# Rebalancing how the row-max matmuls of the full attention are spread over the half-image slots, with a reordered first load of keys and corner tables

A Trainium2 kernel in raw Bass, reviewed for correctness before it was run.

## The reference

~~~python
import numpy as np
import jax
import jax.numpy as jnp
def _softmax(x, axis=-1):
    return jax.nn.softmax(x, axis=axis)
def _gelu(x):
    return jax.nn.gelu(x, approximate=True)
def _silu(x):
    return jax.nn.silu(x)
def _sigmoid(x):
    return jax.nn.sigmoid(x)
def _layernorm(x, axis=-1, eps=1e-5):
    m = jnp.mean(x, axis=axis, keepdims=True)
    v = jnp.var(x, axis=axis, keepdims=True)
    return (x - m) / jnp.sqrt(v + eps)
def _scatter_add(tgt, idx, src, axis=0):
    return tgt.at[idx].add(src)
def _segment_sum(src, seg, n):
    return jax.ops.segment_sum(src, seg, n)
kernel_name = 'mk_vit_tower_d1_tok_img256_03ee64'
def setup_inputs(seed: int = 0):
    np.random.seed(seed)
    _w = jnp.asarray
    def _rec_inputs():
        import jax
        import jax.numpy as jnp
        _rk = jax.random.key(seed)
        x = (-0.000209053 + 0.999977 * jax.random.normal(jax.random.fold_in(_rk, 1), (4, 256, 56, 56), jnp.float32))
        return x
    x = _rec_inputs()
    def _L0_tok_setup():
        import jax, jax.numpy as jnp
        import numpy as np
        B, EMB, HT, WD = (32, 256, 56, 56)
        NH, WS, SHIFTED = (8, 4, True)
        def _rel_indices(ws):
            coords = np.array([[i, j] for i in range(ws) for j in range(ws)])
            rel = coords[None, :, :] - coords[:, None, :] + ws - 1
            return jnp.asarray(rel)
        def _shift_masks(ws):
            m = np.zeros((ws * ws, ws * ws), np.float32)
            s = ws * (ws // 2)
            m[-s:, :-s] = -np.inf
            m[:-s, -s:] = -np.inf
            col = m.reshape(ws, ws, ws, ws).transpose(1, 0, 3, 2).reshape(ws * ws, ws * ws)
            return (jnp.asarray(m), jnp.asarray(col))
        key = jax.random.key(seed)
        ks = jax.random.split(key, 6)
        x = jax.random.normal(ks[0], (B, EMB, HT, WD), jnp.float32)
        s = 1.0 / np.sqrt(EMB)
        w1 = jax.random.uniform(ks[1], (3 * EMB, EMB), jnp.float32, -s, s)
        b1 = jax.random.uniform(ks[2], (3 * EMB,), jnp.float32, -s, s)
        w2 = jax.random.uniform(ks[3], (EMB, EMB), jnp.float32, -s, s)
        b2 = jax.random.uniform(ks[4], (EMB,), jnp.float32, -s, s)
        pos_emb = jax.random.normal(ks[5], (2 * WS - 1, 2 * WS - 1), jnp.float32)
        return {'x': x, 'w1': w1, 'b1': b1, 'w2': w2, 'b2': b2, 'pos_emb': pos_emb}
    _L0_tok_all = _L0_tok_setup()
    _L0_tok_in = {k: v for k, v in _L0_tok_all.items() if k in ('w1', 'b1', 'w2', 'b2', 'pos_emb', )}
    del _L0_tok_all
    def _L0_attn_setup():
        import jax, jax.numpy as jnp
        import numpy as np
        B, N, C, H = (4096, 64, 256, 8)
        key = jax.random.key(seed)
        ks = jax.random.split(key, 6)
        return {'x': jax.random.normal(ks[0], (B, N, C), dtype=jnp.float32), 'qkv_w': jax.random.normal(ks[1], (C, 3 * C), dtype=jnp.float32) * 0.02, 'qkv_b': jax.random.normal(ks[2], (3 * C,), dtype=jnp.float32) * 0.02, 'proj_w': jax.random.normal(ks[3], (C, C), dtype=jnp.float32) * 0.02, 'proj_b': jax.random.normal(ks[4], (C,), dtype=jnp.float32) * 0.02, 'rpb_table': jax.random.normal(ks[5], (2 * N - 1, H), dtype=jnp.float32) * 0.02}
    _L0_attn_all = _L0_attn_setup()
    _L0_attn_in = {k: v for k, v in _L0_attn_all.items() if k in ('qkv_w', 'qkv_b', 'proj_w', 'proj_b', 'rpb_table', )}
    del _L0_attn_all
    def _L0_ffn_setup():
        import jax, jax.numpy as jnp
        import numpy as np
        B, S, D = (8, 4096, 256)
        H = 4 * D
        CAPACITY = 0.5
        key = jax.random.key(seed)
        ks = jax.random.split(key, 6)
        x = jax.random.normal(ks[0], (B, S, D), dtype=jnp.float32)
        attention_mask = jnp.zeros((B, 1, 1, S), dtype=jnp.float32)
        wr = jax.random.normal(ks[1], (D, 1), dtype=jnp.float32) * 0.02
        br = jnp.zeros((1,), dtype=jnp.float32)
        w1 = jax.random.normal(ks[2], (D, H), dtype=jnp.float32) * 0.02
        b1 = jnp.zeros((H,), dtype=jnp.float32)
        w2 = jax.random.normal(ks[3], (H, D), dtype=jnp.float32) * 0.02
        b2 = jnp.zeros((D,), dtype=jnp.float32)
        return {'x': x, 'attention_mask': attention_mask, 'wr': wr, 'br': br, 'w1': w1, 'b1': b1, 'w2': w2, 'b2': b2}
    _L0_ffn_all = _L0_ffn_setup()
    _L0_ffn_in = {k: v for k, v in _L0_ffn_all.items() if k in ('attention_mask', 'wr', 'br', 'w1', 'b1', 'w2', 'b2', )}
    del _L0_ffn_all
    return {
        "x": x,
        "L0_tok_w1": _L0_tok_in["w1"],
        "L0_tok_b1": _L0_tok_in["b1"],
        "L0_tok_w2": _L0_tok_in["w2"],
        "L0_tok_b2": _L0_tok_in["b2"],
        "L0_tok_pos_emb": _L0_tok_in["pos_emb"],
        "L0_attn_qkv_w": _L0_attn_in["qkv_w"],
        "L0_attn_qkv_b": _L0_attn_in["qkv_b"],
        "L0_attn_proj_w": _L0_attn_in["proj_w"],
        "L0_attn_proj_b": _L0_attn_in["proj_b"],
        "L0_attn_rpb_table": _L0_attn_in["rpb_table"],
        "L0_ffn_attention_mask": _L0_ffn_in["attention_mask"],
        "L0_ffn_wr": _L0_ffn_in["wr"],
        "L0_ffn_br": _L0_ffn_in["br"],
        "L0_ffn_w1": _L0_ffn_in["w1"],
        "L0_ffn_b1": _L0_ffn_in["b1"],
        "L0_ffn_w2": _L0_ffn_in["w2"],
        "L0_ffn_b2": _L0_ffn_in["b2"],
    }
def reference(x, L0_tok_w1, L0_tok_b1, L0_tok_w2, L0_tok_b2, L0_tok_pos_emb, L0_attn_qkv_w, L0_attn_qkv_b, L0_attn_proj_w, L0_attn_proj_b, L0_attn_rpb_table, L0_ffn_attention_mask, L0_ffn_wr, L0_ffn_br, L0_ffn_w1, L0_ffn_b1, L0_ffn_w2, L0_ffn_b2):
    import jax
    import jax.numpy as jnp
    def _L0_tok_ref(x, w1, b1, w2, b2, pos_emb):
        import jax, jax.numpy as jnp
        import numpy as np
        B, EMB, HT, WD = (32, 256, 56, 56)
        NH, WS, SHIFTED = (8, 4, True)
        def _rel_indices(ws):
            coords = np.array([[i, j] for i in range(ws) for j in range(ws)])
            rel = coords[None, :, :] - coords[:, None, :] + ws - 1
            return jnp.asarray(rel)
        def _shift_masks(ws):
            m = np.zeros((ws * ws, ws * ws), np.float32)
            s = ws * (ws // 2)
            m[-s:, :-s] = -np.inf
            m[:-s, -s:] = -np.inf
            col = m.reshape(ws, ws, ws, ws).transpose(1, 0, 3, 2).reshape(ws * ws, ws * ws)
            return (jnp.asarray(m), jnp.asarray(col))
        b, c, ht, wd = x.shape
        ws, nh = (WS, NH)
        e = c // nh
        xt = x.reshape(b, c, ht * wd).transpose(0, 2, 1)
        qkv = xt @ w1.T + b1
        qkv = qkv.reshape(b, ht, wd, c, 3)
        if SHIFTED:
            qkv = jnp.roll(qkv, (-ws // 2, -ws // 2), axis=(1, 2))
        Wh, Ww = (ht // ws, wd // ws)
        qkv = qkv.reshape(b, Wh, ws, Ww, ws, e, nh, 3)
        qkv = qkv.transpose(0, 6, 1, 3, 2, 4, 5, 7).reshape(b, nh, Wh, Ww, ws * ws, e, 3)
        Q, K, V = (qkv[..., 0], qkv[..., 1], qkv[..., 2])
        scale = jnp.sqrt(jnp.float32(c / nh))
        wei = jnp.einsum('bhijpe,bhijqe->bhijpq', Q, K) / scale
        rel = _rel_indices(ws)
        wei = wei + pos_emb[rel[..., 0], rel[..., 1]]
        if SHIFTED:
            row_mask, col_mask = _shift_masks(ws)
            wei = wei.at[:, :, -1, :].add(row_mask)
            wei = wei.at[:, :, :, -1].add(col_mask)
        attn = jax.nn.softmax(wei, axis=-1)
        out = jnp.einsum('bhijpq,bhijqe->bhijpe', attn, V)
        out = out.reshape(b, nh, Wh, Ww, ws, ws, e)
        out = out.transpose(0, 2, 4, 3, 5, 1, 6).reshape(b, ht, wd, nh * e)
        out = out.reshape(b, ht * wd, c)
        return out @ w2.T + b2
    def _L0_attn_ref(x, qkv_w, qkv_b, proj_w, proj_b, rpb_table):
        import jax, jax.numpy as jnp
        import numpy as np
        B, N, C, H = (4096, 64, 256, 8)
        Bw, Nw, Cd = x.shape
        nh = rpb_table.shape[1]
        dh = Cd // nh
        scale = dh ** (-0.5)
        qkv = (x @ qkv_w + qkv_b).reshape(Bw, Nw, 3, nh, dh)
        q, k, v = (qkv[:, :, 0], qkv[:, :, 1], qkv[:, :, 2])
        attn = jnp.einsum('bnhd,bmhd->bhnm', q * scale, k)
        coords = jnp.arange(Nw)
        rel_idx = coords[:, None] - coords[None, :] + (Nw - 1)
        bias = jnp.transpose(rpb_table[rel_idx], (2, 0, 1))
        attn = jax.nn.softmax(attn + bias[None], axis=-1)
        out = jnp.einsum('bhnm,bmhd->bnhd', attn, v).reshape(Bw, Nw, Cd)
        return out @ proj_w + proj_b
    def _L0_ffn_ref(x, attention_mask, wr, br, w1, b1, w2, b2):
        import jax, jax.numpy as jnp
        import numpy as np
        B, S, D = (8, 4096, 256)
        H = 4 * D
        CAPACITY = 0.5
        b, s, d = x.shape
        weights = (jnp.einsum('bsd,do->bso', x, wr) + br)[..., 0]
        k = max(1, int(CAPACITY * s))
        kk = k - 1 if k > 1 else 1
        _, idx = jax.lax.top_k(weights, k)
        sel_idx = idx[:, :kk]
        sel = jnp.take_along_axis(x, sel_idx[:, :, None], axis=1)
        h = jax.nn.gelu(jnp.einsum('bkd,dh->bkh', sel, w1) + b1)
        y = jnp.einsum('bkh,hd->bkd', h, w2) + b2
        w_sel = jnp.take_along_axis(weights, sel_idx, axis=1)
        y = y * w_sel[..., None]
        batch_idx = jnp.arange(b)[:, None]
        processed = jnp.zeros_like(x).at[batch_idx, sel_idx].set(y)
        return processed + x
    h = _L0_tok_ref(x, L0_tok_w1, L0_tok_b1, L0_tok_w2, L0_tok_b2, L0_tok_pos_emb)
    h = h + _L0_attn_ref(_layernorm(h, axis=-1), L0_attn_qkv_w, L0_attn_qkv_b, L0_attn_proj_w, L0_attn_proj_b, L0_attn_rpb_table)
    h = h + _L0_ffn_ref(_layernorm(h, axis=-1), L0_ffn_attention_mask, L0_ffn_wr, L0_ffn_br, L0_ffn_w1, L0_ffn_b1, L0_ffn_w2, L0_ffn_b2)
    return h
_drawn_inputs = setup_inputs
def setup_inputs(seed=0):
    import zlib
    import numpy as np
    out = dict(_drawn_inputs(seed))
    spreads = {'L0_ffn_b1': (0.0, 0.8), 'L0_ffn_b2': (0.0, 0.341)}
    factors = {'L0_attn_rpb_table': 200.0}
    for name, (base, spread) in spreads.items():
        noise = np.random.default_rng([zlib.crc32(name.encode()), seed]).standard_normal(out[name].shape)
        drawn = base * np.exp(spread * noise) if base else spread * noise
        out[name] = jnp.asarray(drawn.astype(out[name].dtype))
    for name, factor in factors.items():
        out[name] = (out[name] * factor).astype(out[name].dtype)
    return out
~~~

## The kernel before

This version passed the check below.

Parts that the change does not touch are left out, as marked.

~~~python
from contextlib import ExitStack
import concourse.bass as bass
from concourse import mybir
ALU = mybir.AluOpType
ACT = mybir.ActivationFunctionType
AX = mybir.AxisListType
F32 = mybir.dt.float32
I32 = mybir.dt.int32
U32 = mybir.dt.uint32
F32R = mybir.dt.float32r
B = 4
C = 256
CT = C // 128
SIDE = 56
N = SIDE * SIDE
NH = 8
DH = C // NH
WS = 4
GROUP = SIDE // 2 * WS
UNIT = 2 * GROUP
UNITS = B * N // UNIT
HALFROW = SIDE // 2
CH = 448
CHUNKS = B * N // CH
PER_IMAGE = N // CH
QT = 112
NQ = CH // QT
G = 2
HG = NH // G
FIRST = 64
KT = 1 + (N - FIRST) // 128
SLOTS = 5
STACK = 3 * DH
HID = 4 * C
HT = HID // 128
KEEP = max(1, N // 2) - 1
REL = 127
NEG = -1.0e30
EPS = 1e-5
def view(dram, offset, dims):
    return bass.AP(dram.tensor, offset, dims)
ONE = 1
# ... lines 43 to 50 left out
def setup_tables(nc, d):
    with ExitStack() as ctx:
        sb = lambda n, s, t=F32: ctx.enter_context(nc.sbuf_tensor(n, s, t))
        sem = lambda n: ctx.enter_context(nc.semaphore(n))
# ... lines 55 to 127 left out
def windows_and_qkv(nc, d):
    with ExitStack() as ctx:
        sb = lambda n, s, t=F32: ctx.enter_context(nc.sbuf_tensor(n, s, t))
        ps = lambda n, s: ctx.enter_context(nc.psum_tensor(n, s, F32))
        sems = []
        def sem(name):
            sems.append(ctx.enter_context(nc.semaphore(name)))
# ... lines 135 to 189 left out
        SCALE = 1.0 / float(DH) ** 0.5
        QK = 2 * CT
        ROUNDS = UNITS // 2
# ... lines 193 to 543 left out
                dve.wait_ge(stats_ready, ONE + NQ * (m + 1))
                nc.vector.tensor_tensor(both[:, :, :], stats[:, :, 1:3], stats[:, :, 4:6], ALU.add).then_inc(mv_ready, 1)
                nc.vector.tensor_tensor(apart[:, :], stats[:, :, 1], stats[:, :, 4], ALU.subtract).then_inc(mv_ready, 1)
                dve.wait_ge(mv_ready, ONE + 5 * m + 2)
                nc.vector.tensor_scalar(mean[:, :], both[:, :, 0], 0.5, None, ALU.mult).then_inc(mv_ready, 1)
                nc.vector.tensor_scalar(within[:, :], both[:, :, 1], 1.0 / C, EPS, ALU.mult,
                                        ALU.add).then_inc(mv_ready, 1)
                nc.vector.scalar_tensor_tensor(out=between[:, :], in0=apart[:, :], scalar=0.25, in1=apart[:, :],
                                               op0=ALU.mult, op1=ALU.mult).then_inc(mv_ready, 1)
                dve.wait_ge(mv_ready, ONE + 5 * (m + 1))
                nc.vector.tensor_tensor(veps[:, :], within[:, :], between[:, :], ALU.add).then_inc(veps_ready, 1)
            def offset(m):
                dve.wait_ge(rstd_ready, ONE + m + 1)
                nc.vector.scalar_tensor_tensor(out=off[:, :], in0=mean[:, :], scalar=-1.0, in1=rstd[:, :],
                                               op0=ALU.mult, op1=ALU.mult).then_inc(off_ready, 1)
            def high(m, job):
                dve.wait_ge(full_ready, ONE + QK * m + job + 1)
                dve.wait_ge(lo_ready, ONE + QK * m + job - job % 2)
                dve.wait_ge(parts_out[job % 2], ONE + 32 * (QK // 2 * m + job // 2))
                nc.vector.tensor_copy(hi[job % 2][:, :], full[job % 2][:, :]).then_inc(hi_ready, 1)
            def keep_v2(m, a, bank):
                if a == 0:
                    dve.wait_ge(v2_out, ONE + 16 * m)
                dve.wait_ge(v2_ready, ONE + 2 * m + a + 1)
                nc.vector.tensor_tensor(v2[:, 2 * a:2 * a + 2, :].rearrange("p r c -> p (r c)"), bank[0:QT, :],
                                        bias_v2[:, :, :].rearrange("p r c -> p (r c)"), ALU.add).then_inc(v2_kept, 1)
            third = ps_t[:, 1, :]
            bank = [ps_q[:, i, :] for i in range(2)]
            def one(m, units, norm, project, last=False):
                n, before = 2 * m, m - 2
                if units:
                    logits(n, 0, 1)
                if project:
                    high(before, 0)
                if norm:
                    keep_h(m - 1, 0, bank[1])
                if units:
                    keep_v(n + 1, 1, 1)
                if norm:
                    keep_h(m - 1, 1, third)
                if units:
                    outputs(n, 0, 0)
                if norm:
                    moments(m - 1)
                if project:
                    high(before, 1)
                if units:
                    logits(n + 1, 1, 0)
                    outputs(n, 0, 1)
                    n = n + 1
                    logits(n, 1, 1)
                if norm:
                    offset(m - 1)
                if project:
                    high(before, 2)
                    high(before, 3)
                if units and not last:
                    keep_v(n + 1, 0, 0)
                if project:
                    keep_v2(before, 0, third)
                if units:
                    outputs(n, 1, 0)
                if project:
                    keep_v2(before, 1, bank[1])
                if units:
                    if not last:
                        logits(n + 1, 0, 0)
                    outputs(n, 1, 1)
            nc.vector.tensor_scalar(bias_col2[:, 0:CT], bias_col2[:, 0:CT], SCALE, None, ALU.mult).then_inc(scaled, 1)
            keep_v(0, 0, 0)
            logits(0, 0, 0)
            rounds(dve, one)
        @block.scalar
        def _(act):
            act.wait_ge(consts_in, ONE + 16 * (8 + 2 * CT))
            act.wait_ge(scaled, ONE + 1)
            def keep_qk(n, u, pair, at):
                if pair == 0:
                    act.wait_ge(s_ready, ONE + 2 * (n - u))
                act.wait_ge(qk_ready, ONE + 2 * n + pair + 1)
                for k in range(2):
                    job = 2 * pair + k
                    nc.scalar.activation(qk[u][:, job, :], ps_q[:, at, k * UNIT:(k + 1) * UNIT], ACT.Identity,
                                         bias=bias_col[:, job:job + 1]).then_inc(qk_kept, 1)
            def exps(n, half):
                k = 2 * n + half
                act.wait_ge(shifted, ONE + k + 1)
                nc.scalar.activation(prob[half][:, :, :], logit[half][:, :, :], ACT.Exp).then_inc(prob_ready, 1)
            def keep_t(n, half):
                k = 2 * n + half
                act.wait_ge(t_ready, ONE + k + 1)
                nc.scalar.activation(probT[half][:, :, :].rearrange("p (a h) k -> p a (h k)", a=2),
                                     ps_t[0:GROUP, :, 0:4 * GROUP], ACT.Copy).then_inc(t_kept, 1)
            def keep_sums(n, half):
                k = 2 * n + half
                act.wait_ge(o_ready, ONE + k + 1)
                act.wait_ge(normalized, ONE + k - half)
                nc.scalar.activation(sums[half][:, :], ps_t[:, 0, 0:2 * CT * GROUP], ACT.Copy).then_inc(o_kept, 1)
            def keep(m, job, bank):
                act.wait_ge(q_ready, ONE + QK * m + job + 1)
                act.wait_ge(lo_ready, ONE + QK * m + job - job % 2)
                nc.scalar.activation(full[job % 2][:, :], bank[:, 0:CH], ACT.Identity, bias=bias_col2[:, job:job + 1],
                                     scale=SCALE if job < CT else 1.0).then_inc(full_ready, 1)
            def norm_rows(m):
                act.wait_ge(off_ready, ONE + m + 1)
                act.wait_ge(xT_ready, ONE + CT * m)
                for r in range(NQ):
                    nc.scalar.activation(xn[:, r, :], h1[:, r, :], ACT.Identity, bias=off[:, r:r + 1],
                                         scale=rstd[:, r:r + 1]).then_inc(xn_ready, 1)
            def keep_xT(m):
                act.wait_ge(v2_ready, ONE + 2 * m)
                for c in range(CT):
                    act.wait_ge(xT_ready, ONE + CT * m + c + 1)
                    nc.scalar.activation(xnT[:, c, :], ps_q[:, c, 0:CH], ACT.Copy).then_inc(xT_kept, 1)
            third = ps_t[:, 1, :]
            bank = [ps_q[:, i, :] for i in range(2)]
            def one(m, units, norm, project, last=False):
                n, before = 2 * m, m - 2
                if project:
                    keep(before, 0, third)
                if units:
                    keep_qk(n + 1, 1, 0, 0)
                    keep_qk(n + 1, 1, 1, 0)
                    keep_t(n, 0)
                    exps(n, 1)
                    keep_sums(n, 0)
                    keep_t(n, 1)
                if project:
                    keep(before, 1, bank[0])
                if units:
                    keep_sums(n, 1)
                    exps(n + 1, 0)
                    n = n + 1
                if project:
                    keep(before, 2, third)
                if units and not last:
                    keep_qk(n + 1, 0, 0, 1)
                if project:
                    keep(before, 3, bank[0])
                if units:
                    if not last:
                        keep_qk(n + 1, 0, 1, 1)
                    keep_t(n, 0)
                if norm:
                    norm_rows(m - 1)
                if units:
                    exps(n, 1)
                    keep_sums(n, 0)
                    keep_t(n, 1)
                if norm:
                    keep_xT(m - 1)
                if units:
                    keep_sums(n, 1)
                    if not last:
                        exps(n + 1, 0)
            keep_qk(0, 0, 0, 0)
            keep_qk(0, 0, 1, 1)
            exps(0, 0)
            rounds(act, one)
BLK = 128
AHEAD = 5 * BLK
PHASES = B * G
GROUP_BLOCKS = [range(-(-7 * s // 2), -(-7 * (s + 1) // 2)) for s in range(PER_IMAGE)]
TILE_BLOCK = [7 * s // 2 for s in range(PER_IMAGE)]
MAX_EACH = HG * PER_IMAGE
SPILLS = [10, 22, 10, 22, 10, 22, 16]
TURN_AFTER = 3
SUM_TILES = [(1, 2, 3, 4)] + [(t, t + 1, t + 2) for t in range(5, 23, 3)] + [(23, 24)]
def max_entries():
    entries, ends = [], []
    for s, blocks in enumerate(GROUP_BLOCKS):
        entries += [("max", s, blocks[0], j, c) for j in range(HG) for c in range(PER_IMAGE)]
        for p in range(2):
            entries += [("max", s, r, j, c) for r in blocks[1:] for j in (2 * p, 2 * p + 1) for c in range(PER_IMAGE)]
            entries.append(("turn", s, p))
    for e in [e for e in entries if e[0] == "turn"]:
        at = entries.index(e)
        entries.remove(e)
        entries.insert(min(len(entries), at + TURN_AFTER), e)
    maxes, need = 0, [MAX_EACH * (blocks[-1] + 1) + spill for blocks, spill in zip(GROUP_BLOCKS, SPILLS)]
    need[-1] -= SPILLS[-1]
    for n, e in enumerate(entries):
        maxes += e[0] == "max"
        if maxes == need[len(ends)] and (n + 1 == len(entries) or entries[n + 1][0] == "max"):
            ends.append(n + 1)
    begins = [SPILLS[-1]] + ends[:-1]
    slots = [[(e, 0) for e in range(a, z)] for a, z in zip(begins, ends)]
    slots[-1] += [(e, 1) for e in range(SPILLS[-1])]
    return entries, slots
def full_attention(nc, d):
    with ExitStack() as ctx:
        sb = lambda n, s, t=F32: ctx.enter_context(nc.sbuf_tensor(n, s, t))
        ps = lambda n, s: ctx.enter_context(nc.psum_tensor(n, s, F32))
        sems = []
        def sem(name):
            sems.append(ctx.enter_context(nc.semaphore(name)))
            return sems[-1]
        keys = [sb(f"keys{u}", [STACK + 1, HG, N], F32R) for u in range(2)]
        queries = [sb(f"queries{u}", [STACK + 1, HG, AHEAD], F32R) for u in range(2)]
        values = [sb(f"values{u}", [128, KT, HG * DH]) for u in range(2)]
        corner_hi = sb("corner_hi3", [128, HG, BLK], F32R)
        corner_lo = sb("corner_lo3", [128, HG, BLK], F32R)
        prob = sb("prob3", [128, SLOTS, HG, CH])
        tile_sum = [sb(f"tile_sum{i}", [128, HG, CH]) for i in range(2)]
        ident = sb("ident3", [128, 128])
        ident_r = sb("ident_r", [128, 128], F32R)
        ones = sb("ones3", [128, 2, DH])
        tops = sb("tops", [BLK, HG, 4, PER_IMAGE])
        shift = sb("shift", [BLK, 2, KT, 2])
        shift_rows = [sb(f"shift_rows{p}", [8, BLK], F32R) for p in range(2)]
        den = sb("den3", [128, CH])
        out = [sb(f"out{i}", [128, CH]) for i in range(2)]
        SB = 3
        MB = 3
        ps_s = ps("ps_s3", [128, SB, 512])
        ps_m = ps("ps_m", [128, MB, 512])
        ps_o = ps("ps_o", [128, 512])
        ps_d = ps("ps_d", [128, 512])
        s_ready, exp_done, tile_used, d_used, summed = (
            sem("s_ready3"), sem("exp_done"), sem("tile_used"), sem("d_used"), sem("summed"))
        m_ready, m_used, shift_ready = sem("m_ready"), sem("m_used"), sem("shift_ready")
        id_zero, id_set, idr_set, ones_set, rows_set, tops_set = (
            sem("id_zero3"), sem("id_set3"), sem("idr_set"), sem("ones_set3"), sem("rows_set"), sem("tops_set"))
        k_in = [[sem(f"k_in{u}_{j}") for j in range(HG)] for u in range(2)]
        v_in = [sem(f"v_in{u}") for u in range(2)]
        q_in = [[sem(f"q_in{v}_{pair}") for pair in range(2)] for v in range(2)]
        corner_in, ahead_in = sem("corner_in3"), sem("ahead_in")
        shift_in = [sem(f"shift_in{p}") for p in range(2)]
        o_kept, den_kept, recip_done, out_ready = sem("o_kept3"), sem("den_kept"), sem("recip_done"), sem("out_ready")
        out_out = [sem(f"out_out{u}") for u in range(2)]
        HALVES = PER_IMAGE * PHASES
        TILES = HG * KT
        SUMS = len(SUM_TILES)
        D_ITEMS = SUMS + 1
        BEHIND = SLOTS - 1
        RECIPS = 8
        NORMALIZE_AT = 21
        ROUND = G * PER_IMAGE
        entries, slots = max_entries()
        ENTRIES = len(entries)
        assert ENTRIES % MB == 0
        ADDS = [len(tiles) - 1 for tiles in SUM_TILES]
        ADDS_HALF = sum(ADDS)
        start_counts(nc, sems, {tile_used: BEHIND})
        block = ctx.enter_context(nc.Block())
        class Half:
            def __init__(self, n, k):
                q, r = divmod(k, ROUND)
                self.h = n * ROUND + k
                self.hm = r
                self.s = r % PER_IMAGE
                self.g = r // PER_IMAGE
                self.b = n + q
                self.p = n * G + (G * q + self.g)
                self.u = self.g
                self.v = r % 2
                self.has_before = not (n is FIRST_ROUND and k == 0)
                self.has_next = not (n is FIRST_ROUND and k == HALVES - 1)
        FIRST_ROUND = 0
        def halves(engine, half):
            half(Half(FIRST_ROUND, 0))
            with engine.Fori(0, B - 1) as n:
                for k in range(1, ROUND + 1):
                    half(Half(n, k))
            for k in range((B - 1) * ROUND + 1, B * ROUND):
                half(Half(FIRST_ROUND, k))
        def after(x):
            n = Half(FIRST_ROUND, x.hm + 1)
            n.h = x.h + 1
            wraps = x.s == PER_IMAGE - 1
            n.p = x.p + int(wraps)
            n.b = x.b + int(wraps and x.g == 1)
            return n
        def last_phase(x):
            return isinstance(x.h, int) and x.h >= HALVES - PER_IMAGE
        def score_bank(hm, i):
            return (i + hm) % SB
        def bank_before(hm, i):
            if i >= SB:
                return i - SB + 1
            before = (hm - 1) % ROUND
            return max(k for k in range(TILES) if score_bank(before, k) == score_bank(hm, i)) + 1 - TILES
        def keys_of(t):
            return (0, FIRST) if t == 0 else (FIRST + 128 * (t - 1), 128)
        def entry_of_turn(s, p):
            return entries.index(("turn", s, p))
        def added(t):
            n = 0
            for tiles, adds in zip(SUM_TILES, ADDS):
                if t in tiles:
                    return n + max(1, tiles.index(t))
                n += adds
        @block.sync
        def _(sp):
            def load_keys(x, j):
                for row, part in ((0, 0), (DH, 1), (2 * DH, 0)):
                    sp.dma_start(keys[x.u][row:row + DH, j, :].bitcast(F32),
                                 d.k[x.g, part, j * DH:(j + 1) * DH, bass.ds(x.b * N, N)]).then_inc(k_in[x.u][j], 16)
            def load_values(x):
                cols = slice(x.g * HG * DH, (x.g + 1) * HG * DH)
                sp.dma_start(values[x.u][0:FIRST, 0, :], d.v_rows[x.b, 0:FIRST, cols]).then_inc(v_in[x.u], 16)
                sp.dma_start(values[x.u][:, 1:KT, :],
                             d.v_rows[x.b, FIRST:N, cols].rearrange("(t p) c -> p t c", p=128)).then_inc(v_in[x.u], 16)
            def load_queries(x):
                at = BLK * TILE_BLOCK[x.s]
                w = min(AHEAD, N - at)
                for pair in range(2):
                    rows = slice(2 * pair * DH, 2 * (pair + 1) * DH)
                    for row, part in ((0, 0), (DH, 0), (2 * DH, 1)):
                        sp.dma_start(queries[x.v][row:row + DH, 2 * pair:2 * pair + 2, 0:w].bitcast(F32),
                                     d.q[x.g, part, rows, bass.ds(x.b * N + at, w)].rearrange("(j d) n -> d j n", j=2)
                                     ).then_inc(q_in[x.v][pair], 16)
            def load_ahead(x):
                for row, part in ((0, 0), (DH, 0), (2 * DH, 1)):
                    sp.dma_start(queries[1 - x.v][row:row + DH, :, 4 * BLK:5 * BLK].bitcast(F32),
                                 d.q[x.g, part, :, bass.ds(x.b * N, BLK)].rearrange("(j d) n -> d j n", j=HG)
                                 ).then_inc(ahead_in, 16)
            def load_corner(x):
                sp.dma_start(corner_hi[:, :, :].bitcast(F32), d.corner[x.g, :, 0]).then_inc(corner_in, 16)
                sp.dma_start(corner_lo[:, :, :].bitcast(F32), d.corner[x.g, :, 1]).then_inc(corner_in, 16)
            def shifts(x, p):
                sp.wait_ge(m_used, ONE + ENTRIES * x.p + entry_of_turn(x.s, p) + 1)
                for j in range(2):
                    sp.dma_start(queries[x.v][STACK:STACK + 1, 2 * p + j, 0:4 * BLK].bitcast(F32),
                                 shift_rows[p][j:8:2, :].bitcast(F32)).then_inc(shift_in[p], 16)
            def store(x):
                sp.wait_ge(out_ready, ONE + x.h + 1)
                sp.dma_start(d.a2[G * PER_IMAGE * x.b + G * x.s + x.g], out[x.v][:, :]).then_inc(out_out[x.v], 16)
            def half(x):
                y = after(x)
                if x.has_next:
                    sp.wait_ge(s_ready, ONE + TILES * x.h)
                    load_queries(y)
                    if y.s == PER_IMAGE - 1 and not last_phase(y):
                        load_ahead(after(y))
                    more = not last_phase(x)
                    if more and x.s < HG:
                        load_keys(phase_after(x), x.s)
                    if more and x.s == 1:
                        load_corner(phase_after(x))
                    if more and x.s == HG:
                        load_values(phase_after(x))
                    shifts(y, 0)
                if x.has_before:
                    store(half_before(x))
                if x.has_next:
                    shifts(y, 1)
            def phase_after(x):
                y = Half(FIRST_ROUND, (x.hm // PER_IMAGE + 1) * PER_IMAGE)
                y.p, y.b = x.p + 1, x.b + x.g
                return y
            def half_before(x):
                y = Half(FIRST_ROUND, (x.hm - 1) % ROUND)
                y.h = x.h - 1
                y.b = x.b - int(x.hm == 0)
                return y
            first = Half(FIRST_ROUND, 0)
            load_queries(first)
            for j in range(HG):
                load_keys(first, j)
            load_corner(first)
            load_values(first)
            for p in range(2):
                shifts(first, p)
            halves(sp, half)
            store(Half(FIRST_ROUND, HALVES - 1))
            for u in range(2):
                sp.wait_ge(out_out[u], ONE + 8 * HALVES)
        @block.gpsimd
        def _(pool):
            nc.gpsimd.memset(ident[:, :], 0.0).then_inc(id_zero, 1)
            pool.wait_ge(id_zero, ONE + 1)
            nc.gpsimd.affine_select(out=ident[:, :], in_=ident[:, :], compare_op=ALU.not_equal, fill=1.0, base=0,
                                    pattern=[[-1, 128]], channel_multiplier=1).then_inc(id_set, 1)
            pool.wait_ge(id_set, ONE + 1)
            nc.gpsimd.tensor_copy(ident_r[:, :], ident[:, :]).then_inc(idr_set, 1)
            pool.wait_ge(idr_set, ONE + 1)
            nc.gpsimd.memset(ones[:, 1, :], 1.0).then_inc(rows_set, 1)
            for u in range(2):
                pool.wait_ge(rows_set, ONE + u + 1)
                nc.gpsimd.memset(keys[u][STACK:STACK + 1, :, :].bitcast(F32), 1.0).then_inc(rows_set, 1)
            def normalize(h, v):
                pool.wait_ge(recip_done, ONE + RECIPS * (h + 1))
                nc.gpsimd.tensor_tensor(out[v][:, :], out[v][:, :], den[:, :], ALU.mult).then_inc(out_ready, 1)
            def half(x):
                n = 0
                for k, tiles in enumerate(SUM_TILES):
                    if x.has_before or k > 1:
                        pool.wait_ge(d_used, ONE + x.h * D_ITEMS + (k if k > 1 else k - 1))
                    for before, t in zip(tiles, tiles[1:]):
                        pool.wait_ge(exp_done, ONE + x.h * TILES + HG * (t + 1))
                        left = prob[:, before % SLOTS, :, :]
                        if before != tiles[0]:
                            pool.wait_ge(summed, ONE + x.h * ADDS_HALF + n)
                            left = tile_sum[k % 2][:, :, :]
                        nc.gpsimd.tensor_tensor(tile_sum[k % 2][:, :, :], left, prob[:, t % SLOTS, :, :],
                                                ALU.add).then_inc(summed, 1)
                        n += 1
                        if t == NORMALIZE_AT and x.has_before:
                            normalize(x.h - 1, 1 - x.v)
            half(Half(FIRST_ROUND, 0))
            half(Half(FIRST_ROUND, 1))
            with pool.Fori(1, HALVES // 2) as h:
                for v in range(2):
                    x = Half(FIRST_ROUND, 2 + v)
                    x.h = 2 * h + v
                    half(x)
            normalize(HALVES - 1, (HALVES - 1) % 2)
        @block.tensor
        def _(pe):
            pe.wait_ge(idr_set, ONE + 1)
            def score(x, t, j):
                at, k = keys_of(t)
                i = HG * t + j
                if t == 0 and j % 2 == 0:
                    pe.wait_ge(shift_in[j // 2], ONE + 32 * (x.h + 1))
                if x.has_before or i >= SB:
                    pe.wait_ge(exp_done, ONE + x.h * TILES + bank_before(x.hm, i))
                o = ps_s[0:k, score_bank(x.hm, i), :]
                last = t == KT - 1 and x.s == 0
                own = (CH * x.s) % BLK
                mm = nc.tensor.matmul(o[:, 0:CH], keys[x.u][:, j, at:at + k], queries[x.v][:, j, own:own + CH],
                                      start=True, stop=not last, skip_group_check=last)
                if last:
                    for part in (corner_hi, corner_lo):
                        mm = nc.tensor.matmul(o[:, 0:BLK], ident_r[:, :], part[:, j, :],
                                              start=False, stop=part is corner_lo, skip_group_check=True)
                mm.then_inc(s_ready, 1)
            def weigh(x, t):
                pe.wait_ge(exp_done, ONE + x.h * TILES + HG * (t + 1))
                if t == 0:
                    pe.wait_ge(o_kept, ONE + x.h)
                    if x.s == 0:
                        pe.wait_ge(v_in[x.u], ONE + 32 * (x.b + 1))
                for j in range(HG):
                    mm = nc.tensor.matmul(ps_o[j * DH:(j + 1) * DH, 0:CH], values[x.u][:, t, j * DH:(j + 1) * DH],
                                          prob[:, t % SLOTS, j, :], start=(t == 0), stop=(t == KT - 1))
                mm.then_inc(tile_used, 1)
            def total(x, k):
                if k == 0:
                    pe.wait_ge(den_kept, ONE + x.h)
                else:
                    pe.wait_ge(summed, ONE + x.h * ADDS_HALF + sum(ADDS[:k]))
                for j in range(HG):
                    moving = prob[:, 0, j, :] if k == 0 else tile_sum[(k - 1) % 2][:, j, :]
                    mm = nc.tensor.matmul(ps_d[j * DH:(j + 1) * DH, 0:CH], ones[:, int(k > 0), :], moving,
                                          start=(k == 0), stop=(k == SUMS))
                mm.then_inc(d_used, 1)
            def fill(y, e, next_phase):
                kind, group, *what = entries[e]
                p = y.p + next_phase
                if not (isinstance(p, int) and p == 0 and e < MB):
                    pe.wait_ge(m_used, ONE + ENTRIES * p + e - MB + 1)
                if kind == "turn":
                    pair, = what
                    pe.wait_ge(shift_ready, ONE + 2 * PER_IMAGE * p + 2 * group + pair + 1)
                    base = TILE_BLOCK[group]
                    nc.tensor.transpose(ps_m[0:8, e % MB, 0:BLK],
                                        shift[:, pair, base:base + 4, :].rearrange("q b j -> q (b j)"),
                                        ident[:, :]).then_inc(m_ready, 1)
                    return
                r, j, c = what
                u, v = (y.u + next_phase) % 2, (y.v + group + PER_IMAGE * next_phase - y.s) % 2
                very_first = isinstance(p, int) and p == 0 and group == 0
                ahead = r == GROUP_BLOCKS[group][0] and not very_first
                if group == 0 and r == 0 and c == 0:
                    pe.wait_ge(k_in[u][j], ONE + 48 * (y.b + int(next_phase and y.g == 1) + 1))
                    if j == 0 and not very_first:
                        pe.wait_ge(ahead_in, ONE + 48 * p)
                if j % 2 == 0 and c == 0 and r == (0 if very_first else GROUP_BLOCKS[group][1]):
                    pe.wait_ge(q_in[v][j // 2], ONE + 24 * (y.h - y.v) + 48)
                tile = queries[1 - v if ahead else v]
                at = 4 * BLK if ahead else BLK * (r - TILE_BLOCK[group])
                rows = min(BLK, N - BLK * r)
                corner = r == 0 and c == PER_IMAGE - 1
                if corner and j == 0:
                    pe.wait_ge(corner_in, ONE + 32 * (p + 1))
                o = ps_m[0:rows, e % MB, :]
                mm = nc.tensor.matmul(o[:, 0:CH], tile[0:STACK, j, at:at + rows], keys[u][0:STACK, j, c * CH:(c + 1) * CH],
                                      start=True, stop=not corner, skip_group_check=corner)
                if corner:
                    mm = nc.tensor.matmul(o[:, CH - BLK:CH], corner_hi[:, j, :], ident_r[:, :],
                                          start=False, stop=True, skip_group_check=True)
                mm.then_inc(m_ready, 1)
            bursts = {i: [] for i in range(TILES)}
            for t in range(KT):
                i = HG * (t + 1) + 3
                bursts[i % TILES].append((weigh, t, i >= TILES))
            bursts[HG * 4 + 3].append((total, 0, False))
            for k, tiles in enumerate(SUM_TILES):
                i = HG * tiles[-1] + 15
                while not bursts[i % TILES]:
                    i += 1
                bursts[i % TILES].append((total, k + 1, i >= TILES))
            for i in bursts:
                bursts[i].sort(key=lambda item: not item[2])
            def half(x):
                y = after(x)
                slot = [(e, n) for e, n in slots[y.s] if not (n and last_phase(y))] if x.has_next else []
                done = 0
                for i in range(TILES):
                    score(x, i // HG, i % HG)
                    while done < len(slot) and (done + 1) * TILES <= (i + 1) * len(slot):
                        fill(y, *slot[done])
                        done += 1
                    for what, k, of_before in bursts[i]:
                        if not of_before:
                            what(x, k)
                        elif x.has_before:
                            what(before(x), k)
            def before(x):
                y = Half(FIRST_ROUND, (x.hm - 1) % ROUND)
                y.h = x.h - 1
                return y
            for e in range(slots[0][-1][0] + 1):
                fill(Half(FIRST_ROUND, 0), e, 0)
            pe.wait_ge(ones_set, ONE + 5)
            pe.wait_ge(rows_set, ONE + 3)
            halves(pe, half)
            end = Half(FIRST_ROUND, HALVES - 1)
            weigh(end, KT - 1)
            for i in range(TILES):
                for what, k, of_before in bursts[i]:
                    if of_before and what is total:
                        total(end, k)
        @block.scalar
# ... lines 1070 to 1094 left out
        def _(dve):
# ... lines 1096 to 1125 left out
            KEEP_AT = 4
            RECIP_SCORES = [2 * HG * (k + 3) + HG for k in range(RECIPS)]
# ... lines 1128 to 1154 left out
PAY = C + 2
COEF, TOKEN = C, C + 1
TILES = N // QT
KEPT = KEEP + 1
ROWS = 128
UNIT_TILES = 4
FFN_TILES = [UNIT_TILES] * (B * KEPT // ROWS // UNIT_TILES) + [B * KEPT // ROWS % UNIT_TILES]
UNITS5 = len(FFN_TILES)
DIGIT = 4
BITS = [max(0, 31 - DIGIT * (k + 1)) for k in range(-(-31 // DIGIT))]
WAYS = 1 << DIGIT
STEPS = len(BITS) + 5
PAYS = 3
AROUND = 33
SPOTS_UP = 4
SPOTS_DOWN = 4
SPOTS = SPOTS_UP + SPOTS_DOWN
CHUNK_AT = [2 * m for m in range(16)] + [AROUND + 3 * k for k in range(CHUNKS - 16)]
SCALE_BEHIND, NORM_BEHIND, BASE_BEHIND, GATE_BEHIND = 2, 3, 4, 5
SEARCH_AFTER = [CHUNK_AT[PER_IMAGE * (b + 1) - 1] + GATE_BEHIND for b in range(B)]
# ... lines 1175 to 1190 left out
def gated_ffn(nc, d):
    with ExitStack() as ctx:
        sb = lambda n, s, t=F32: ctx.enter_context(nc.sbuf_tensor(n, s, t))
        ps = lambda n, s: ctx.enter_context(nc.psum_tensor(n, s, F32))
        sem = lambda n: ctx.enter_context(nc.semaphore(n))
        half_at, step_at, scatter_at, scattered = aside()
        chunk_at = {at: m for m, at in enumerate(CHUNK_AT)}
        UNIT_OF_IMAGE = B * KEPT // ROWS // UNIT_TILES // B
# ... lines 1199 to 1207 left out
        END = unit_spot(UNITS5, 0)
# ... lines 1209 to 1278 left out
        TALLY_STEP, FIRST_TRIAL, STEP_OPS = 2, 10, 6
        SPARE_STEP = FIRST_TRIAL + STEP_OPS * (len(BITS) - 1) + 7
        LAST_STEP = SPARE_STEP + 14
# ... lines 1282 to 1711 left out
def vit_tower(nc, d):
    def scratch(name, shape, dt=F32):
        return nc.dram_tensor(name, shape, dt, kind="Internal").ap()
# ... lines 1715 to 1730 left out
def kernel(**inputs):
# ... lines 1732 to 1764 left out
    for name, a in arrays.items():
        a = np.ascontiguousarray(a)
        launch[f"in_{name}"] = a
        ap = nc.dram_tensor(f"in_{name}", a.shape, mb.dt.from_np(a.dtype), kind="ExternalInput").ap()
        d.__dict__[name] = ap
    d.out = nc.dram_tensor("out", (CHUNKS, CH, C), F32, kind="ExternalOutput").ap()
# ... lines 1771 to 1774 left out
~~~

## The change

Each half of an image's attention also runs the score-max matmuls that the next half needs, plus a spill of the group after it. The new `SPILLS` make every slot carry exactly 100 maxes and two turns, where slots previously carried between 96 and 106 maxes, so the tensor engine's side work is spread evenly beside the 100 score matmuls. In the prologue, the corner tables are fetched right after head 0's keys. The first corner max then does not wait behind the keys of the other heads.

~~~diff
--- before.py
+++ after.py
@@ -705,9 +705,9 @@
 PHASES = B * G
 GROUP_BLOCKS = [range(-(-7 * s // 2), -(-7 * (s + 1) // 2)) for s in range(PER_IMAGE)]
 TILE_BLOCK = [7 * s // 2 for s in range(PER_IMAGE)]
 MAX_EACH = HG * PER_IMAGE
-SPILLS = [10, 22, 10, 22, 10, 22, 16]
+SPILLS = [10, 26, 14, 30, 18, 34, 22]
 TURN_AFTER = 3
 SUM_TILES = [(1, 2, 3, 4)] + [(t, t + 1, t + 2) for t in range(5, 23, 3)] + [(23, 24)]
 def max_entries():
     entries, ends = [], []
@@ -898,11 +898,12 @@
                 y.b = x.b - int(x.hm == 0)
                 return y
             first = Half(FIRST_ROUND, 0)
             load_queries(first)
-            for j in range(HG):
+            load_keys(first, 0)
+            load_corner(first)
+            for j in range(1, HG):
                 load_keys(first, j)
-            load_corner(first)
             load_values(first)
             for p in range(2):
                 shifts(first, p)
             halves(sp, half)
~~~

## The check

The check is the build for the chip, then a run in the instruction-level simulator with its race detector on. The run must end, and the outputs must be finite and agree with the reference within bounds. The ways it can end:

A. it passes
B. a data race: two accesses to the same memory (SBUF, PSUM or DRAM) that nothing orders, a PSUM bank conflict among them
C. a semaphore race: a wait that different increments can meet, or an increment or clear that is not ordered with a wait and can change what the wait sees
D. deadlock or hang: instructions wait on each other for ever, whether the build finds the cycle, the simulator stops, or the run times out
E. NaN or inf turns up in an output or on the way
F. wrong values: finite, but they differ from the reference by more than the check allows
G. a read of memory that was never written or still holds another tile's data, or an access out of bounds
H. the build refuses the kernel: no space, an operand or instruction that the hardware rules do not allow, or a check of the builder such as low-precision accumulation
I. the chip stops the program with an error

## The review, before the run

**Slot arithmetic.** `MAX_EACH` is 28 and the groups cover blocks 0-3, 4-6, 7-10, 11-13, 14-17, 18-20 and 21-24. The new `need` is 122, 222, 322, 422, 522, 622, 700. Slot 0 begins at entry 22 and slot 6 ends with 22 entries of the next phase. Every slot has 100 maxes and 2 turns, so 102 entries. `ENTRIES` stays 714, divisible by `MB` = 3. The order of `entries` is unchanged, so bank rotation and the `m_ready`/`m_used` numbering hold.

**Prologue loads.** `load_keys`, `load_corner` and `load_values` use separate semaphores with unchanged totals. Safe.

**Phase spill, 16 to 22.** Entry 21 is head 3, chunk 0. It waits `k_in[u][3]`, which was loaded in the half with `x.s` = 3, and slot 6 runs in the half with `x.s` = 5. The query block comes from `load_ahead` under `ahead_in`. Safe.

**Spills 26, 14, 18.** All are within the 28 first-block entries, so `ahead` is true. The tile is `queries[1 - v]` = `queries[y.v]`, whose `q_in` pairs were, for 26 and 14, waited for earlier in the same slot; for 18 only pair 1 was. Safe for 26 and 14, likely for 18.

**Spills 30 and 34.** These exceed 28, so the slot reaches `GROUP_BLOCKS[group][1]`, where `ahead` is false and `tile = queries[v]`. For group `y.s + 1`, `v = 1 - y.v = x.v`. That is the buffer of the half now being scored, and it will be refilled for half `y.h + 1`.

Take slot 3 in the first phase: x is half 2, y is half 3, `y.v` = 1, group 4, `v` = 0. The last two entries are (r=15, j=0, c=0) and (c=1).
- The wait is `24 * (y.h - y.v) + 48` = 96 above ONE, which the loads of halves 0 and 2 already satisfied. Half 4's tile would need 144.
- The matmul therefore reads `queries[0][0:STACK, 0, 128:256]` with half 2's rows still in place, block 8 where 15 was meant.
- In the PE loop, entry index 100 needs `101 * 100 <= (i + 1) * 102`, so i = 99. Both matmuls are issued after the last score of half 2.
- On the sync queue, half 3 begins with `sp.wait_ge(s_ready, ONE + TILES * x.h)`, which is 300 and is met by that last score. `load_queries(y)` then writes `queries[0]` for half 4.
- The earlier `m_used` waits in `shifts` cover only the turns of group 3, which precede these entries. Nothing makes the DMA wait for the two fills, and nothing makes the fills wait for the DMA. The written columns 0:640 cover 128:256. This is an unordered read and write of SBUF.

In the old version every read of `queries[x.v]` came before the last score, so `s_ready` covered it.

**Slot 5** places six such entries at indices 96 to 101, the first at i = 95. In the first phase the weak wait passes and the last two entries race as above. In the second phase y is half 12, `y.v` = 0, `v` = 1, and the wait is 336 above ONE. Halves 1 to 11 supply only 288. The load of half 13 needs `s_ready` at 1200, while PE stands after score 96 of half 11, at 1196. That is a cycle, and the run would hang there. It comes nine halves after the first race.

**Numerics.** A max from wrong rows only changes the softmax shift, which cancels between numerator and denominator unless exp overflows or underflows. Wrong values are therefore not the likeliest first symptom. All bytes read have been written, so an uninitialised read is unlikely.

**Not visible.** The vector engine's walk over the slots is left out. The even slot lengths give no reason to suspect it.

**Least trusted place:** the `q_in` wait and `tile = queries[1 - v if ahead else v]` in `fill`, under spills above 28.

Chances: A 2%, B 73%, C 2%, D 19%, E 1%, F 2%, G 0.5%, H 0.5%, I 0%.

Forecast: B.

## The result

The version failed with a data race.

~~~text
RaceCondition: Single-core race (core 0)
WRITE(queries0) without proper synchronization with prior op READ(queries0) which is PE instruction #6285, but this WRITE is only synchronized with PE instructions through #6284. The current op is SDMA packets on HWDGE queue of SP (qSPDynamicHW) engines 0,1,2,3,4,5,6,7,8,9,10,11,12,13,14,15 (#627 on engine 0).
Prior Instruction I-7063 :  PE Matmult wait:S[q_in0_0]>=R[PE_tmp_5065] out=[dt.float32@ps_m_set+1024:[[1536, 128], [1, 448]]] in=[dt.float32r@keys0_set:[[12544, 96], [1, 448]], dt.float32r@queries0_set+128:[[2560, 96], [1, 128]]] start_tensor_calc=True stop_tensor_calc=True tile_size=(128, 128) tile_position=(0, 0)  update:S[m_ready]++1
Current Instruction I-2999 :  SP DMACopy out=[dt.float32@queries0_set:[[2560, 32], [640, 2], [1, 640]], R64[SP_bcreg0_lo:SP_bcreg0_hi]] in=[dt.float32@q_parts_set:R[SP_tmp_2997][[12544, 32], [401408, 2], [1, 640]], R64[SP_bcreg0_lo:SP_bcreg0_hi]] queue=qSPDynamicHW mode=Copy oob_is_err=True cce_op=AluOpType.bypass single_packet=False ant_dge_precooked=True  update:S[q_in0_0]+=16
~~~

## The repair

A later version passed the same check. Against the failing version:

~~~diff
--- before.py
+++ after.py
@@ -700,19 +700,19 @@
             keep_qk(0, 0, 1, 1)
             exps(0, 0)
             rounds(act, one)
 BLK = 128
 AHEAD = 5 * BLK
 PHASES = B * G
 GROUP_BLOCKS = [range(-(-7 * s // 2), -(-7 * (s + 1) // 2)) for s in range(PER_IMAGE)]
 TILE_BLOCK = [7 * s // 2 for s in range(PER_IMAGE)]
 MAX_EACH = HG * PER_IMAGE
-SPILLS = [10, 26, 14, 30, 18, 34, 22]
+SPILLS = [10, 26, 14, 28, 17, 28, 19]
 TURN_AFTER = 3
 SUM_TILES = [(1, 2, 3, 4)] + [(t, t + 1, t + 2) for t in range(5, 23, 3)] + [(23, 24)]
 def max_entries():
     entries, ends = [], []
     for s, blocks in enumerate(GROUP_BLOCKS):
         entries += [("max", s, blocks[0], j, c) for j in range(HG) for c in range(PER_IMAGE)]
         for p in range(2):
             entries += [("max", s, r, j, c) for r in blocks[1:] for j in (2 * p, 2 * p + 1) for c in range(PER_IMAGE)]
             entries.append(("turn", s, p))
~~~

## Why

**The cause.** The cause is the `SPILLS` entries above 28: the 30 gives the reported race, and by the code the 34 has the same fault. `MAX_EACH = HG * PER_IMAGE` is 28. A spill of up to 28 takes only the first block of the following group. For that block `fill` has `ahead` true and reads `queries[1 - v]`, which is `queries[y.v]`. The new 30 and 34 run on into `GROUP_BLOCKS[group][1]`, where `ahead` is false. `tile = queries[1 - v if ahead else v]` then picks `queries[v]`. For group `y.s + 1` that is `queries[x.v]`, the buffer still holding the half being scored and due to be refilled for half `y.h + 1`.

**The message, matched to the code.** Operand `ps_m_set+1024` with partition step 1536 = 3 × 512 is bank 2. `queries0_set+128` with 128 columns is head 0, columns 128:256. `keys0_set` from offset 0 with 448 columns is `u` = 0, head 0, chunk 0.
- Entry `("max", 4, 15, 0, 0)` has 420 maxes and 8 turns before it, so e = 428 and 428 % `MB` = 2.
- Its `at` is `BLK * (15 - 14)` = 128.
- The corresponding group 6 entry is e = 628, bank 1, so it is not the one named.

The spill of 30 gives `need` = 392 + 30 = 422. Maxes 420 and 421, counted from 0, are therefore the last two entries of the 102-entry slot. In `half`, entry index 100 needs `101 * 100 <= (i + 1) * 102`, first true at i = 99. Both matmuls are thus issued after the last score of the half.

**Order of events.** In image 0's first phase x is half 2 and y is half 3.
1. PE issues score 99 of half 2, which brings `s_ready` to 300 above `ONE`. This fits #6284.
2. PE issues the fill of (15, 0, 0), which fits #6285. Its wait is `24 * (y.h - y.v) + 48` = 96, already supplied by the loads of halves 0 and 2. The load of half 4 would bring 144.
3. SP, in its `half` for half 3, passes `sp.wait_ge(s_ready, ONE + TILES * x.h)` at 300. `load_queries(y)` then writes `queries[0]` for half 4. Its first DMA covers partitions 0-31, heads 0 and 1, columns 0:640, and updates `q_in0_0`, as printed.

The write is ordered after step 1 but not after step 2.

**The repair.** The changes that matter are 30 → 28 and 34 → 28. Slots 3 and 5 now stop at 420 and 616 maxes, the end of a first block, so no fill reads `queries[x.v]` past the first block of its next group. This is a cure: the unordered reads are gone, not merely hidden. By the code it also removes the stale rows and the predicted later hang in slot 5. In image 0's second phase that slot would wait for 336 on `q_in[1]` with 288 supplied, and the next load needs `s_ready` at 1200 while PE stands at 1196. The hang was not run, since the race ended the run first.

The changes 18 → 17 and 22 → 19 have nothing to do with this race. Both old numbers were below 28, and they only shift load between slots. The prologue order of `load_corner` stays in the passing version, so it is innocent.

**Left open.** The `tile` choice and the `q_in` wait in `fill` are unchanged and together still unsafe for a spill above 28. Changing only the 30 and the 34 was not run.

## On a chip

By the code, yes. Nothing orders the DMA with the matmul, so the matmul may read half 2's rows, half 4's rows or a mix; a wrong max only moves the softmax shift, so the output may survive unless exp overflows or underflows, but the semaphore counts predict a true hang in slot 5 of the second phase (not run). That unsynchronised access to the same memory is a real hazard is stated in the Trainium skill, "Trainium Architecture — The Big Picture"; the rest follows from the code.

## The review in hindsight

The review forecast B and was right. The deciding step was to compare each new spill with 28 and then work out `v` for the first entry past it: "That is the buffer of the half now being scored, and it will be refilled for half `y.h + 1`." It then placed that entry at i = 99, after the last score that `s_ready` covers, and showed that the `q_in` wait of 96 was already met.

The report names the same read: `queries0`, columns 128:256, head 0, on `q_in0_0`, with synchronisation ending one PE instruction earlier. The review also ranked the slot 5 hang as later than the race. The run does not confirm the hang, but it agrees with the order in that the race was reported first. No real flaw stands out in the chain.

## What to carry to other kernels

When a schedule table is rebalanced, find the largest number that the buffer choice and wait formulas were written for, and test every new entry against it; here it was one block of 28. Work moved past the instruction whose semaphore frees a buffer is no longer covered by that semaphore, so list which reads come after the last increment. For a wait that grows with a loop index, check with real counts that it demands the load it needs and not an earlier one.
